# A change to a kernel

A Trainium2 kernel in raw Bass. Each change is traced through the code before it is run; then its result is given, and at the end why.

## The reference

~~~python
import numpy as np
import jax
import jax.numpy as jnp
def _softmax(x, axis=-1):
    return jax.nn.softmax(x, axis=axis)
def _gelu(x):
    return jax.nn.gelu(x, approximate=True)
def _silu(x):
    return jax.nn.silu(x)
def _sigmoid(x):
    return jax.nn.sigmoid(x)
def _layernorm(x, axis=-1, eps=1e-05):
    m = jnp.mean(x, axis=axis, keepdims=True)
    v = jnp.var(x, axis=axis, keepdims=True)
    return (x - m) / jnp.sqrt(v + eps)
def _scatter_add(tgt, idx, src, axis=0):
    return tgt.at[idx].add(src)
def _segment_sum(src, seg, n):
    return jax.ops.segment_sum(src, seg, n)
kernel_name = 'mk_cond_resid_d1_seqx_r8_a8d91d'
def setup_inputs(seed: int=0):
    np.random.seed(seed)
    _w = jnp.asarray
    def _rec_inputs():
        import jax
        import jax.numpy as jnp
        _rk = jax.random.key(seed)
        x = -0.000125 + 0.9999 * jax.random.normal(jax.random.fold_in(_rk, 1), (128, 32, 512), jnp.float32)
        _lenS = 32 - jax.random.randint(jax.random.fold_in(_rk, 7), (128,), 0, max(1, 32 // 4) + 1, jnp.int32)
        _lenS2 = 32 - jax.random.randint(jax.random.fold_in(_rk, 8), (128,), 0, max(1, 32 // 4) + 1, jnp.int32)
        itok_B_3_7 = jax.random.randint(jax.random.fold_in(_rk, 11), (128,), 3, 8, jnp.int32)
        return (x, itok_B_3_7)
    x, itok_B_3_7 = _rec_inputs()
    def _L0_cond_setup():
        import jax, jax.numpy as jnp
        import numpy as np
        MAX_LORAS, OUT, IN = (8, 512, 512)
        B, S = (4, 256)
        key = jax.random.key(seed)
        k1, k2, k3 = jax.random.split(key, 3)
        x = jax.random.normal(k1, (B, S, IN), dtype=jnp.float32)
        weight = jax.random.normal(k2, (MAX_LORAS, OUT, IN), dtype=jnp.float32) * 0.02
        adapter_ids = jax.random.randint(k3, (B,), 0, MAX_LORAS, dtype=jnp.int32)
        return {'x': x, 'weight': weight, 'adapter_ids': adapter_ids}
    _L0_cond_all = _L0_cond_setup()
    _L0_cond_in = {k: v for k, v in _L0_cond_all.items() if k in ('weight',)}
    del _L0_cond_all
    return {'x': x, 'itok_B_3_7': itok_B_3_7, 'L0_cond_weight': _L0_cond_in['weight']}
def reference(x, itok_B_3_7, L0_cond_weight):
    import jax
    import jax.numpy as jnp
    def _L0_cond_ref(x, weight, adapter_ids):
        import jax, jax.numpy as jnp
        import numpy as np
        MAX_LORAS, OUT, IN = (8, 512, 512)
        B, S = (4, 256)
        w = weight[adapter_ids]
        return jnp.einsum('bsi,boi->bso', x, w)
    x = x + _L0_cond_ref(x, L0_cond_weight, itok_B_3_7)
    return x
_drawn_inputs = setup_inputs
def setup_inputs(seed=0):
    import zlib
    import numpy as np
    out = dict(_drawn_inputs(seed))
    spreads = {}
    factors = {}
    for name, (base, spread) in spreads.items():
        noise = np.random.default_rng([zlib.crc32(name.encode()), seed]).standard_normal(out[name].shape)
        drawn = base * np.exp(spread * noise) if base else spread * noise
        out[name] = jnp.asarray(drawn.astype(out[name].dtype))
    for name, factor in factors.items():
        out[name] = (out[name] * factor).astype(out[name].dtype)
    return out
~~~

## The kernel

This version passes the check below. Lines that stand in the diff are not repeated here, as marked.

~~~python
from contextlib import ExitStack
import numpy as np
import concourse.bass as bass
from concourse import mybir
from concourse.alu_op_type import AluOpType as ALU
B, S, D, ADAPTERS = 128, 32, 512, 8
P = 128
# ... lines 8 to 34 stand in the diff
            return ctx.enter_context(nc.sbuf_tensor(name, shape, dt))
        def ps(name, shape, dt):
            return ctx.enter_context(nc.psum_tensor(name, shape, dt))
        def sem(name):
# ... lines 39 to 59 stand in the diff
        ids_i = sb("ids_i", [P, 1], i32)
        is_own = sb("is_own", [P, ADAPTERS], bf16)
        tiles_i = sb("tiles_i", [P, ADAPTERS], i32)
        key = sb("key", [P, ADAPTERS], f32)
        sorted_key = sb("sorted_key", [1, ADAPTERS], i32)
        masked = sb("masked", [P, ADAPTERS], f32)
        own_key = sb("own_key", [P, 1], f32)
        own_rank = sb("own_rank", [P, 1], f32)
# ... lines 68 to 148 stand in the diff
                nc.gpsimd.iota(out_, pattern, base=base, channel_multiplier=per_partition,
                               allow_small_or_imprecise_dtypes=True).then_inc(constants_ready, 1)
            nc.gpsimd.memset(ones[:, :], 1.0).then_inc(constants_ready, 1)
            iota(adapter_no[:, :], [[1, ADAPTERS]], 0, 0)
# ... lines 153 to 246 stand in the diff
            def link(ins):
# ... lines 248 to 269 stand in the diff
            link(nc.vector.tensor_tensor_reduce(out=key[:, :], in0=masked[:, :], in1=tiles_i[:, :], scale=float(SEQS),
                                                scalar=0.0, op0=ALU.mult, op1=ALU.add, accum_out=start_slot[:, 0:1]))
            link(nc.vector.tensor_tensor_reduce(out=key[:, :], in0=earlier_own, in1=is_own[:, :], scale=1.0,
                                                scalar=start_slot[:, 0:1], op0=ALU.mult, op1=ALU.add,
                                                accum_out=slot[:, 0:1]))
# ... lines 275 to 353 stand in the diff
            pe.wait_ge(own_ready, 1)
            nc.tensor.matmul(counts, ones[:, :], is_own[:, :], start=True, stop=True)
# ... lines 356 to 432 stand in the diff
~~~

## The check

Each version is built for the chip and then run in the instruction-level simulator with its race detector on. The run must end, and the outputs must be finite and agree with the reference within bounds. A version can fail by a data race, a semaphore race, a deadlock, NaN or inf, wrong values, a read of memory that it has not written, or a refusal by the build. The simulator fills memory that was never written with NaN and refuses most reads of bytes that still belong to an earlier tile.

## Change 1, to the kernel above

~~~diff
--- before.py
+++ after.py
@@ -8,27 +8,26 @@
 SEQS = P // S
 MIN_TILES = B // SEQS
 MAX_TILES = (B + ADAPTERS * (SEQS - 1)) // SEQS
-UNROLL = 4
-AHEAD = UNROLL
-TABLE = MAX_TILES + AHEAD
+SLOTS = SEQS * MAX_TILES
 CHUNKS = D // P
-Q = 32
-KG = P // Q
-HALVES = 2
-HO = D // HALVES
-QUARTERS = 4
-W_ROUNDS = ADAPTERS - 1
-WARM_UP = 38
-CREDIT = 4
+X_BUFS = 6
+XT_BUFS = 3
+W_BUFS = 3
+OUT_BUFS = 4
+ROUND = MIN_TILES // ADAPTERS
+SP_STORES_FROM = MIN_TILES - ROUND
+FIRST_SLOTS = 4 * SEQS
+WARM_UP = 30
 NO_ROW = B * S
+NO_SEQ = B
+TAIL_SLOTS = SLOTS - SEQS * SP_STORES_FROM
 KEY = ADAPTERS
 MAX_KEY = MIN_TILES * KEY + ADAPTERS - 1
-def routed_adapter_kernel(nc, x, ids, weight, out):
+def routed_adapter_kernel(nc, x_t, ids, w_t, out):
     f32, f32r, bf16, i32 = (mybir.dt.float32, mybir.dt.float32r, mybir.dt.bfloat16, mybir.dt.int32)
     COPY = mybir.ActivationFunctionType.Copy
-    x_rows = x.rearrange("b s d -> (b s) d")
+    SP_ENGINE = mybir.EngineType.SP
     out_rows = out.rearrange("b s d -> (b s) d")
-    weight_v = weight.rearrange("a (h m o) (k i) -> a h k o m i", h=HALVES, o=Q, k=KG)
     ctx = ExitStack()
     with ctx:
         def sb(name, shape, dt):
@@ -39,21 +38,22 @@
             return ctx.enter_context(nc.semaphore(name))
         w_hi = sb("w_hi", [P, ADAPTERS, CHUNKS, D], f32r)
         w_lo = sb("w_lo", [P, ADAPTERS, CHUNKS, D], f32r)
-        w_raw = [sb(f"w_raw{h}", [P, HO // Q, P], f32) for h in range(HALVES)]
-        x_tile = [sb(f"x_tile{s}", [P, D], f32) for s in range(UNROLL)]
-        out_tile = [sb(f"out_tile{s}", [P, D], f32) for s in range(UNROLL)]
-        xt_hi = [sb(f"xt_hi{s}", [P, CHUNKS, P], f32r) for s in range(2)]
-        xt_lo = [sb(f"xt_lo{s}", [P, CHUNKS, P], f32r) for s in range(2)]
-        row_of = sb("row_of", [P, TABLE], i32)
-        row_now = [sb(f"row_now{s}", [P, 2], i32) for s in range(UNROLL)]
-        rank_of_tile = sb("rank_of_tile", [1, TABLE], i32)
-        adapter_of_rank = sb("adapter_of_rank", [1, ADAPTERS], i32)
+        w_raw = [sb(f"w_raw{n}", [P, CHUNKS, D], f32) for n in range(W_BUFS)]
+        x_raw = [sb(f"x_raw{n}", [P, SEQS, CHUNKS, S], f32) for n in range(X_BUFS)]
+        xt_hi = [sb(f"xt_hi{n}", [P, CHUNKS, SEQS, S], f32r) for n in range(XT_BUFS)]
+        xt_lo = [sb(f"xt_lo{n}", [P, CHUNKS, SEQS, S], f32r) for n in range(XT_BUFS)]
+        out_tile = [sb(f"out_tile{n}", [P, D], f32) for n in range(OUT_BUFS)]
+        row_of = sb("row_of", [P, MAX_TILES], i32)
+        seq_of = sb("seq_of", [1, SLOTS], i32)
+        spare = sb("spare", [1, TAIL_SLOTS], f32)
+        seq_to = sb("seq_to", [1, TAIL_SLOTS], i32)
+        rank_of_tile = sb("rank_of_tile", [1, MAX_TILES], i32)
         tile_count = sb("tile_count", [1, 1], i32)
-        identity = sb("identity", [P, P], f32)
+        identity = sb("identity", [P, CHUNKS, P], f32)
         earlier = sb("earlier", [P, P], bf16)
         ones = sb("ones", [P, P], bf16)
         adapter_no = sb("adapter_no", [P, ADAPTERS], f32)
-        slot_no = sb("slot_no", [P, SEQS * TABLE], f32)
+        slot_no = sb("slot_no", [P, SLOTS], f32)
         seq_off = sb("seq_off", [P, P], bf16)
         row_in_seq = sb("row_in_seq", [P, 1], i32)
         row_base = sb("row_base", [P, 1], f32)
@@ -68,81 +68,102 @@
         own_rank_b = sb("own_rank_b", [P, 1], bf16)
         start_slot = sb("start_slot", [P, 1], f32)
         slot = sb("slot", [P, 1], f32)
-        in_slot = sb("in_slot", [P, SEQS * TABLE], bf16)
+        in_slot = sb("in_slot", [P, SLOTS], bf16)
         tiles_f = sb("tiles_f", [1, 1], f32)
         warm = sb("warm", [1, 1], f32)
-        xt_ps = [ps(f"xt_ps{s}", [P, CHUNKS, P], f32) for s in range(2)]
-        w_ps = [ps(f"w_ps{s}", [P, 2, HO], f32) for s in range(2)]
-        out_ps = [ps(f"out_ps{s}", [P, D], f32) for s in range(UNROLL)]
-        w0_ps = [out_ps[0][:, :], out_ps[1][:, :], w_ps[0][:, :, :].rearrange("p c o -> p (c o)"),
-                 w_ps[1][:, :, :].rearrange("p c o -> p (c o)")]
-        route_ps = out_ps[UNROLL - 1]
-        earlier_own = route_ps[:, 0:ADAPTERS]
-        counts = route_ps[:, ADAPTERS:2 * ADAPTERS]
-        seq_of_slot = route_ps[:, 2 * ADAPTERS:2 * ADAPTERS + SEQS * TABLE]
-        rank_sums = out_ps[UNROLL - 2][0:1, 0:TABLE]
+        out_ps = [ps(f"out_ps{n}", [P, D], f32) for n in range(OUT_BUFS)]
+        count_ps = ps("count_ps", [P, 2, ADAPTERS], f32)
+        slot_ps = ps("slot_ps", [P, SLOTS], f32)
+        rank_ps = ps("rank_ps", [1, MAX_TILES], f32)
+        warm_ps = ps("warm_ps", [P, P], f32)
+        counts, earlier_own = count_ps[:, 0, :], count_ps[:, 1, :]
         ids_loaded = sem("ids_loaded")
         constants_ready = sem("constants_ready")
-        buffers_clean = sem("buffers_clean")
+        identity_clean = sem("identity_clean")
         own_ready = sem("own_ready")
         counts_ready = sem("counts_ready")
         ranks_ready = sem("ranks_ready")
         slots_ready = sem("slots_ready")
         slots_summed = sem("slots_summed")
+        seqs_ready = sem("seqs_ready")
         rows_ready = sem("rows_ready")
         tables_ready = sem("tables_ready")
         route_step = sem("route_step")
-        row_copied = sem("row_copied")
-        x_loaded = [sem(f"x_loaded{s}") for s in range(UNROLL)]
-        stored = [sem(f"stored{s}") for s in range(UNROLL)]
-        rank_0_loaded = sem("rank_0_loaded")
-        w_loaded = [sem(f"w_loaded{h}") for h in range(HALVES)]
-        xt_ready = sem("xt_ready")
-        hi_ready = sem("hi_ready")
-        lo_ready = sem("lo_ready")
-        product_ready = sem("product_ready")
-        out_added = sem("out_added")
-        w_turned = sem("w_turned")
+        x_loaded = [sem(f"x_loaded{n}") for n in range(X_BUFS)]
+        w0_loaded = [sem(f"w0_loaded{c}") for c in range(CHUNKS)]
+        w_loaded = [sem(f"w_loaded{n}") for n in range(W_BUFS)]
+        x_hi_ready = sem("x_hi_ready")
+        x_lo_ready = sem("x_lo_ready")
+        w_plus_one = sem("w_plus_one")
         w_hi_ready = sem("w_hi_ready")
         w_lo_ready = sem("w_lo_ready")
-        def done(n):
-            return n + CREDIT
-        def load_rank_0(eng, blocks):
+        product_ready = sem("product_ready")
+        out_copied = sem("out_copied")
+        stored = [sem(f"stored{n}") for n in range(OUT_BUFS)]
+        tail_stored = [sem(f"tail_stored{n}") for n in range(OUT_BUFS)]
+        CONSTANTS = {"ones": 1, "adapter_no": 2, "earlier": 3, "slot_no": 4, "seq_off": 5, "row_in_seq": 6, "identity": 7}
+        def load_rank_0(eng, chunks):
             a = eng.value_load(sorted_key[0:1, 0:1], min_val=0, max_val=MAX_KEY) & (KEY - 1)
-            for n in blocks:
-                eng.dma_start(out_tile[n][:, :], weight[bass.ds(a, 1), n * P:(n + 1) * P, :].rearrange("a o i -> (a o) i")
-                              ).then_inc(rank_0_loaded, 16)
-        CONSTANTS = {"ones": 1, "adapter_no": 2, "earlier": 3, "slot_no": 4, "seq_off": 5, "row_in_seq": 6, "identity": 7}
-        def quarter(w, j, n):
-            u, h = n // 2, n % 2
-            at = w[:, bass.ds(j, 1), 2 * u:2 * u + 2, h * HO:(h + 1) * HO]
-            return at.rearrange("p a c o -> p (a c) o")
+            for c in chunks:
+                eng.dma_start(w_raw[0][:, c, :], w_t[bass.ds(a, 1), :, c, :].rearrange("a p o -> (a p) o")
+                              ).then_inc(w0_loaded[c], 16)
+        def wait_w_loaded(eng, rank, c):
+            if rank == 0:
+                eng.wait_ge(w0_loaded[c], 16)
+            else:
+                loads_into_buffer = rank // W_BUFS + (rank % W_BUFS != 0)
+                eng.wait_ge(w_loaded[rank % W_BUFS], 16 * loads_into_buffer)
+        def weight_steps(t):
+            rank, c = (t - 1) // CHUNKS + 1, (t - 1) % CHUNKS
+            return [(rank, c)] if 1 <= rank < ADAPTERS and t >= 1 else []
+        def conditional(eng, t, tiles):
+            return eng.If(tiles > t)
         block = ctx.enter_context(nc.Block())
         @block.sync
         def _(sp):
             sp.dma_start(ids_i[:, :], ids.rearrange("(b o) -> b o", o=1)).then_inc(ids_loaded, 16)
-            for s in (xt_ready, hi_ready, lo_ready, product_ready, out_added, w_turned, w_hi_ready, w_lo_ready):
-                sp.sem_inc(s, CREDIT)
             sp.wait_ge(ranks_ready, 1)
             load_rank_0(sp, (0, 1))
-            def load_half(h, a, its_key):
-                for k in range(KG):
-                    sp.dma_start(w_raw[h][Q * k:Q * k + Q, :, :],
-                                 weight_v[bass.ds(a, 1), h, k, :, :, :].rearrange("a o m i -> (a o) m i"),
-                                 cond=None if its_key is None else its_key >= KEY).then_inc(w_loaded[h], 16)
-            def adapter(j):
-                return sp.value_load(adapter_of_rank[0:1, bass.ds(j, 1)], min_val=0, max_val=ADAPTERS - 1)
-            sp.wait_ge(ranks_ready, 2)
-            sp.wait_ge(rows_ready, 2)
-            second = adapter(1)
-            for h in range(HALVES):
-                load_half(h, second, None)
-            with sp.Fori(2, ADAPTERS) as j:
-                a = adapter(j)
-                its_key = sp.value_load(sorted_key[0:1, bass.ds(j, 1)], min_val=0, max_val=MAX_KEY)
-                for h in range(HALVES):
-                    sp.wait_ge(w_turned, done(j * QUARTERS - QUARTERS + 3 + h))
-                    load_half(h, a, its_key)
+            def seqs(table, t, highest):
+                _, values = nc.values_load_multi_w_load_instructions(
+                    table[0:1, SEQS * t:SEQS * t + SEQS], engines=[SP_ENGINE], min_val=0, max_val=highest)
+                return values
+            def load_x(t):
+                n = t % X_BUFS
+                if t >= X_BUFS:
+                    sp.wait_ge(x_lo_ready, t - X_BUFS + 1)
+                for m, b in enumerate(seqs(seq_of, t, NO_SEQ)):
+                    sp.dma_start(x_raw[n][:, m, :, :], x_t[bass.ds(b, 1), :, :, :].rearrange("b p c r -> (b p) c r")
+                                 ).then_inc(x_loaded[n], 16)
+            def store(t):
+                n = t % OUT_BUFS
+                values = seqs(seq_to, t - SP_STORES_FROM, B + TAIL_SLOTS - 1)
+                sp.wait_ge(out_copied, t + 1)
+                for m, b in enumerate(values):
+                    sp.dma_start(out[bass.ds(b, 1), :, :].rearrange("b s d -> (b s) d"),
+                                 out_tile[n][S * m:S * m + S, :]).then_inc(tail_stored[n], 16)
+            sp.wait_ge(seqs_ready, 1)
+            for t in range(FIRST_SLOTS // SEQS):
+                load_x(t)
+            sp.wait_ge(seqs_ready, 2)
+            sp.wait_ge(tables_ready, 1)
+            for t in range(FIRST_SLOTS // SEQS, MIN_TILES):
+                load_x(t)
+            tiles = sp.value_load(tile_count[0:1, 0:1], min_val=MIN_TILES, max_val=MAX_TILES)
+            for t in range(SP_STORES_FROM, MAX_TILES):
+                if t + ROUND < MAX_TILES:
+                    with conditional(sp, t + ROUND, tiles):
+                        load_x(t + ROUND)
+                if t < MIN_TILES:
+                    store(t)
+                else:
+                    with conditional(sp, t, tiles):
+                        store(t)
+            for t in range(MIN_TILES - OUT_BUFS, MIN_TILES):
+                sp.wait_ge(tail_stored[t % OUT_BUFS], 16 * SEQS * ((t - SP_STORES_FROM) // OUT_BUFS + 1))
+            for t in range(MIN_TILES, MAX_TILES):
+                with conditional(sp, t, tiles):
+                    sp.wait_ge(tail_stored[t % OUT_BUFS], 16 * SEQS * ((t - SP_STORES_FROM) // OUT_BUFS + 1))
         @block.gpsimd
         def _(pool):
             def iota(out_, pattern, base, per_partition):
@@ -153,94 +174,80 @@
             pool.wait_ge(constants_ready, CONSTANTS["ones"])
             nc.gpsimd.affine_select(out=earlier[:, :], in_=ones[:, :], compare_op=ALU.is_ge, fill=0.0,
                                     base=-1, pattern=[[1, P]], channel_multiplier=-1).then_inc(constants_ready, 1)
-            iota(slot_no[:, :], [[1, SEQS * TABLE]], 0, 0)
+            iota(slot_no[:, :], [[1, SLOTS]], 0, 0)
             iota(seq_off[:, :], [[0, P]], -B, 1)
             nc.gpsimd.iota(row_in_seq[:, :], [[0, 1]], base=0, channel_multiplier=1).then_inc(constants_ready, 1)
-            nc.gpsimd.memset(identity[:, :], 0.0).then_inc(row_copied, 1)
-            pool.wait_ge(row_copied, 1)
-            nc.gpsimd.affine_select(out=identity[:, :], in_=identity[:, :], compare_op=ALU.not_equal, fill=1.0,
-                                    base=0, pattern=[[-1, P]], channel_multiplier=1).then_inc(constants_ready, 1)
-            def gather(s, rows):
+            nc.gpsimd.memset(identity[:, :, :], 0.0).then_inc(identity_clean, 1)
+            pool.wait_ge(identity_clean, 1)
+            nc.gpsimd.affine_select(out=identity[:, :, :], in_=identity[:, :, :], compare_op=ALU.not_equal, fill=1.0,
+                                    base=0, pattern=[[0, CHUNKS], [-1, P]], channel_multiplier=1).then_inc(constants_ready, 1)
+            pool.wait_ge(rows_ready, 1)
+            for t in range(SP_STORES_FROM):
+                n = t % OUT_BUFS
+                pool.wait_ge(out_copied, t + 1)
                 nc.gpsimd.indirect_dma_start(
-                    out=x_tile[s][:, :], out_offset=None, in_=x_rows,
-                    in_offset=bass.IndirectOffsetOnAxis(ap=rows, axis=0),
-                    bounds_check=NO_ROW - 1, oob_is_err=False).then_inc(x_loaded[s], 16)
-            def scatter(s, rows):
-                nc.gpsimd.indirect_dma_start(
-                    out=out_rows, out_offset=bass.IndirectOffsetOnAxis(ap=rows, axis=0),
-                    in_=out_tile[s][:, :], in_offset=None,
-                    bounds_check=NO_ROW - 1, oob_is_err=False).then_inc(stored[s], 16)
-            def take_rows(t, s, round_no):
-                if not (isinstance(round_no, int) and round_no == 0):
-                    pool.wait_ge(stored[s], 16 * round_no)
-                nc.gpsimd.tensor_copy(row_now[s][:, :], row_of[:, bass.ds(t, 2, AHEAD)]).then_inc(row_copied, 1)
-            for s in (2, 3):
-                nc.gpsimd.memset(x_tile[s][:, :], 0.0).then_inc(buffers_clean, 1)
-            pool.wait_ge(rows_ready, 1)
-            pool.wait_ge(buffers_clean, UNROLL)
-            for s in range(UNROLL):
-                gather(s, row_of[:, s:s + 1])
-            pool.wait_ge(rows_ready, 2)
-            take_rows(0, 0, 0)
-            def start_step(t, s, round_no):
-                pool.wait_ge(out_added, done(t + 1))
-                pool.wait_ge(row_copied, t + 2)
-                if not (isinstance(t, int) and t + 1 == MAX_TILES):
-                    take_rows(t + 1, (s + 1) % UNROLL, round_no + (s + 1) // UNROLL)
-            def round_of_steps(r):
-                for s in range(UNROLL):
-                    start_step(r * UNROLL + s, s, r)
-                    gather(s, row_now[s][:, 1:2])
-                    scatter(s, row_now[s][:, 0:1])
-            round_of_steps(0)
-            with pool.Fori(1, W_ROUNDS) as r:
-                round_of_steps(r)
-            tiles = pool.value_load(tile_count[0:1, 0:1], min_val=MIN_TILES, max_val=MAX_TILES)
-            def last_step(t):
-                s = t % UNROLL
-                start_step(t, s, t // UNROLL)
-                if t + AHEAD < MAX_TILES:
-                    with pool.If(tiles > t + AHEAD):
-                        gather(s, row_now[s][:, 1:2])
-                scatter(s, row_now[s][:, 0:1])
-            for t in range(W_ROUNDS * UNROLL, MIN_TILES):
-                last_step(t)
-            for t in range(MIN_TILES, MAX_TILES):
-                with pool.If(tiles > t):
-                    last_step(t)
-            for s in range(UNROLL):
-                pool.wait_ge(stored[s], 16 * ((tiles + (UNROLL - 1 - s)) >> 2))
+                    out=out_rows, out_offset=bass.IndirectOffsetOnAxis(ap=row_of[:, t:t + 1], axis=0),
+                    in_=out_tile[n][:, :], in_offset=None,
+                    bounds_check=NO_ROW - 1, oob_is_err=False).then_inc(stored[n], 16)
+            for n in range(OUT_BUFS):
+                pool.wait_ge(stored[n], 16 * (SP_STORES_FROM // OUT_BUFS))
         @block.scalar
         def _(act):
             act.wait_ge(constants_ready, CONSTANTS["ones"])
             nc.scalar.activation(warm[:, :], ones[0:1, 0:1], COPY)
             act.wait_ge(ranks_ready, 1)
             load_rank_0(act, (2, 3))
-            def split_x(t, s):
-                act.wait_ge(xt_ready, done(t + 1))
-                act.wait_ge(product_ready, done(t - 1))
-                nc.scalar.activation(xt_hi[s % 2][:, :, :], xt_ps[s % 2][:, :, :], COPY).then_inc(hi_ready, 1)
-            def split_weight(j, n):
-                act.wait_ge(w_turned, done(j * QUARTERS + n + 1))
-                nc.scalar.activation(quarter(w_hi, j, n), w_ps[n % 2][:, :, :], COPY).then_inc(w_hi_ready, 1)
-            def split_rank_0(c):
-                act.wait_ge(w_turned, done(c + 1))
-                nc.scalar.activation(w_hi[:, 0, c, :], w0_ps[c], COPY).then_inc(w_hi_ready, 1)
-            split_rank_0(0)
-            split_x(0, 0)
-            split_rank_0(1)
-            split_rank_0(2)
-            split_rank_0(3)
-            with act.Fori(0, W_ROUNDS) as r:
-                for s in range(UNROLL):
-                    split_x(r * UNROLL + s + 1, s + 1)
-                    split_weight(r + 1, s)
-            for t in range(W_ROUNDS * UNROLL + 1, MIN_TILES):
-                split_x(t, t)
+            def load_rank(j):
+                n = j % W_BUFS
+                k = act.value_load(sorted_key[0:1, j:j + 1], min_val=0, max_val=MAX_KEY)
+                if j >= W_BUFS:
+                    act.wait_ge(w_lo_ready, (j - W_BUFS) * CHUNKS + CHUNKS)
+                act.dma_start(w_raw[n][:, :, :], w_t[bass.ds(k & (KEY - 1), 1), :, :, :].rearrange("a p c o -> (a p) c o"),
+                              cond=k >= KEY if j >= W_BUFS else None, max_dma_last_dim=4 * D).then_inc(w_loaded[n], 16)
+            def split_x(t):
+                act.wait_ge(x_loaded[t % X_BUFS], 16 * SEQS * (t // X_BUFS + 1))
+                if t >= XT_BUFS:
+                    act.wait_ge(product_ready, t - XT_BUFS + 1)
+                nc.scalar.activation(xt_hi[t % XT_BUFS][:, :, :, :],
+                                     x_raw[t % X_BUFS][:, :, :, :].rearrange("p m c r -> p c m r"),
+                                     COPY).then_inc(x_hi_ready, 1)
+            def split_weight(j, c):
+                act.wait_ge(w_plus_one, j + CHUNKS if j else c + 1)
+                nc.scalar.activation(w_hi[:, j, c, :], w_raw[j % W_BUFS][:, c, :], COPY).then_inc(w_hi_ready, 1)
+            def copy_out(t):
+                n = t % OUT_BUFS
+                act.wait_ge(product_ready, t + 1)
+                before = t - OUT_BUFS
+                if 0 <= before < SP_STORES_FROM:
+                    act.wait_ge(stored[n], 16 * (before // OUT_BUFS + 1))
+                elif before >= SP_STORES_FROM:
+                    act.wait_ge(tail_stored[n], 16 * SEQS * ((before - SP_STORES_FROM) // OUT_BUFS + 1))
+                nc.scalar.activation(out_tile[n][:, :], out_ps[n][:, :], COPY).then_inc(out_copied, 1)
+            split_weight(0, 0)
+            split_weight(0, 1)
+            split_x(0)
+            split_weight(0, 2)
+            split_weight(0, 3)
+            load_rank(1)
+            split_x(1)
+            load_rank(2)
+            for t in range(MIN_TILES - 2):
+                split_x(t + 2)
+                for j, c in weight_steps(t):
+                    split_weight(j, c)
+                copy_out(t)
+                if t % ROUND == 0 and t // ROUND + 2 < ADAPTERS and t:
+                    load_rank(t // ROUND + 2)
             tiles = act.value_load(tile_count[0:1, 0:1], min_val=MIN_TILES, max_val=MAX_TILES)
-            for t in range(MIN_TILES, MAX_TILES):
-                with act.If(tiles > t):
-                    split_x(t, t)
+            for t in range(MIN_TILES - 2, MAX_TILES):
+                if t + 2 < MAX_TILES:
+                    with conditional(act, t + 2, tiles):
+                        split_x(t + 2)
+                if t < MIN_TILES:
+                    copy_out(t)
+                else:
+                    with conditional(act, t, tiles):
+                        copy_out(t)
         @block.vector
         def _(dve):
             steps = [0]
@@ -248,22 +255,16 @@
                 steps[0] += 1
                 ins.then_inc(route_step, 1)
                 dve.wait_ge(route_step, steps[0])
-            for s in (0, 1):
-                nc.vector.memset(x_tile[s][:, :], 0.0).then_inc(buffers_clean, 1)
-            dve.wait_ge(ids_loaded, 16)
-            dve.wait_ge(constants_ready, CONSTANTS["adapter_no"])
-            nc.vector.tensor_scalar(is_own[:, :], adapter_no[:, :], ids_i[:, 0:1], None, ALU.is_equal).then_inc(own_ready, 1)
             dve.wait_ge(constants_ready, CONSTANTS["row_in_seq"])
             link(nc.vector.tensor_scalar(row_in_seq[:, :], row_in_seq[:, :], S - 1, None, ALU.bitwise_and))
             link(nc.vector.tensor_scalar(row_base[:, :], row_in_seq[:, :], float(NO_ROW), None, ALU.add))
+            dve.wait_ge(ids_loaded, 16)
+            nc.vector.tensor_scalar(is_own[:, :], adapter_no[:, :], ids_i[:, 0:1], None, ALU.is_equal).then_inc(own_ready, 1)
             dve.wait_ge(counts_ready, 1)
             link(nc.vector.tensor_scalar(tiles_i[:, :], counts, 1.0 / SEQS, 0.375, ALU.mult, ALU.add))
             link(nc.vector.scalar_tensor_tensor(out=key[:, :], in0=tiles_i[:, :], scalar=float(KEY),
                                                 in1=adapter_no[:, :], op0=ALU.mult, op1=ALU.add))
             nc.vector.max(sorted_key[0:1, :], key[0:1, :]).then_inc(ranks_ready, 1)
-            dve.wait_ge(ranks_ready, 1)
-            nc.vector.tensor_scalar(adapter_of_rank[0:1, :], sorted_key[0:1, :], KEY - 1, None,
-                                    ALU.bitwise_and).then_inc(ranks_ready, 1)
             link(nc.vector.tensor_tensor_reduce(out=masked[:, :], in0=key[:, :], in1=is_own[:, :], scale=1.0,
                                                 scalar=0.0, op0=ALU.mult, op1=ALU.add, accum_out=own_key[:, 0:1]))
             link(nc.vector.tensor_scalar(masked[:, :], key[:, :], own_key[:, 0:1], None, ALU.is_gt))
@@ -275,79 +276,61 @@
             nc.vector.tensor_scalar(in_slot[:, :], slot_no[:, :], slot[:, 0:1], None, ALU.is_equal).then_inc(slots_ready, 1)
             link(nc.vector.tensor_reduce(out=own_rank[:, :], in_=masked[:, :], axis=mybir.AxisListType.X, op=ALU.add))
             nc.vector.tensor_copy(own_rank_b[:, :], own_rank[:, :]).then_inc(slots_ready, 1)
+            dve.wait_ge(slots_summed, 1)
+            for columns in (slice(0, FIRST_SLOTS), slice(FIRST_SLOTS, SLOTS)):
+                nc.vector.tensor_scalar(seq_of[0:1, columns], slot_ps[0:1, columns], float(NO_SEQ), None,
+                                        ALU.add).then_inc(seqs_ready, 1)
+            tail = slice(SLOTS - TAIL_SLOTS, SLOTS)
+            link(nc.vector.scalar_tensor_tensor(out=spare[0:1, :], in0=slot_ps[0:1, tail], scalar=0.0,
+                                                in1=slot_no[0:1, 0:TAIL_SLOTS], op0=ALU.is_ge, op1=ALU.mult))
+            link(nc.vector.scalar_tensor_tensor(out=seq_to[0:1, :], in0=slot_ps[0:1, tail], scalar=float(B),
+                                                in1=spare[0:1, :], op0=ALU.add, op1=ALU.add))
             link(nc.vector.tensor_reduce(out=tiles_f[0:1, :], in_=tiles_i[0:1, :], axis=mybir.AxisListType.X, op=ALU.add))
             nc.vector.tensor_copy(tile_count[0:1, :], tiles_f[0:1, :]).then_inc(tables_ready, 1)
-            dve.wait_ge(slots_summed, 1)
-            by_place = seq_of_slot.rearrange("p (t m) -> p m t", m=SEQS)
-            for columns in (slice(0, AHEAD), slice(AHEAD, TABLE)):
-                for m in range(SEQS):
-                    rows = slice(S * m, S * m + S)
-                    last = nc.vector.tensor_scalar(row_of[rows, columns], by_place[rows, m, columns], float(S),
-                                                   row_base[rows, 0:1], ALU.mult, ALU.add)
-                last.then_inc(rows_ready, 1)
             dve.wait_ge(slots_summed, 2)
-            nc.vector.tensor_copy(rank_of_tile[0:1, :], rank_sums).then_inc(tables_ready, 1)
-            def split_x(t, s):
-                dve.wait_ge(hi_ready, done(t + 1))
-                nc.vector.tensor_tensor(xt_lo[s % 2][:, :, :], xt_ps[s % 2][:, :, :],
-                                        xt_hi[s % 2][:, :, :].bitcast(f32), ALU.subtract).then_inc(lo_ready, 1)
-            def turn_weight(j, n):
-                u, h = n // 2, n % 2
-                dve.wait_ge(w_loaded[h], j * (16 * KG))
-                dve.wait_ge(w_lo_ready, done(j * QUARTERS + n - 1))
-                nc.vector.transpose(
-                    w_ps[n % 2][:, :, :].rearrange("p c (m o) -> p c m o", o=Q),
-                    w_raw[h][:, :, :].rearrange("p m (q c) -> p c m q", c=CHUNKS)[:, 2 * u:2 * u + 2, :, :]
-                ).then_inc(w_turned, 1)
-            def split_weight(j, n):
-                dve.wait_ge(w_hi_ready, done(j * QUARTERS + n + 1))
-                nc.vector.tensor_tensor(quarter(w_lo, j, n), w_ps[n % 2][:, :, :], quarter(w_hi, j, n).bitcast(f32),
+            nc.vector.tensor_copy(rank_of_tile[0:1, :], rank_ps[0:1, :]).then_inc(tables_ready, 1)
+            def add_one(j, chunks):
+                diagonal = w_raw[j % W_BUFS][:, :, :].rearrange("p c (k o) -> p (c k) o", o=P)[
+                    :, chunks.start * (CHUNKS + 1):(chunks.stop - 1) * (CHUNKS + 1) + 1:CHUNKS + 1, :]
+                for c in range(chunks.start, chunks.stop):
+                    wait_w_loaded(dve, j, c)
+                nc.vector.tensor_tensor(diagonal, diagonal, identity[:, chunks, :], ALU.add).then_inc(w_plus_one, 1)
+            def split_weight(j, c):
+                dve.wait_ge(w_hi_ready, j * CHUNKS + c + 1)
+                nc.vector.tensor_tensor(w_lo[:, j, c, :], w_raw[j % W_BUFS][:, c, :], w_hi[:, j, c, :].bitcast(f32),
                                         ALU.subtract).then_inc(w_lo_ready, 1)
-            def add_x(t, s, round_no):
-                dve.wait_ge(product_ready, done(t + 1))
-                if not (isinstance(round_no, int) and round_no == 0):
-                    dve.wait_ge(stored[s], round_no * 16)
-                nc.vector.tensor_tensor(out_tile[s][:, :], out_ps[s][:, :], x_tile[s][:, :],
-                                        ALU.add).then_inc(out_added, 1)
-            def split_rank_0(c):
-                dve.wait_ge(w_hi_ready, done(c + 1))
-                nc.vector.tensor_tensor(w_lo[:, 0, c, :], w0_ps[c], w_hi[:, 0, c, :].bitcast(f32),
-                                        ALU.subtract).then_inc(w_lo_ready, 1)
-            split_rank_0(0)
-            split_x(0, 0)
-            split_rank_0(1)
-            split_rank_0(2)
-            split_rank_0(3)
-            def round_of_steps(r):
-                for s in range(UNROLL):
-                    if isinstance(r, int) and s == 0:
-                        split_x(1, 1)
-                        turn_weight(1, 0)
-                    else:
-                        turn_weight(r + 1, s)
-                        split_x(r * UNROLL + s + 1, s + 1)
-                    if isinstance(r, int) and s == 0:
-                        add_x(0, 0, 0)
-                        split_weight(1, 0)
-                    else:
-                        split_weight(r + 1, s)
-                        add_x(r * UNROLL + s, s, r)
-            round_of_steps(0)
-            with dve.Fori(1, W_ROUNDS) as r:
-                round_of_steps(r)
+            def split_x(t):
+                dve.wait_ge(x_hi_ready, t + 1)
+                nc.vector.tensor_tensor(xt_lo[t % XT_BUFS][:, :, :, :],
+                                        x_raw[t % X_BUFS][:, :, :, :].rearrange("p m c r -> p c m r"),
+                                        xt_hi[t % XT_BUFS][:, :, :, :].bitcast(f32), ALU.subtract).then_inc(x_lo_ready, 1)
+            dve.wait_ge(constants_ready, CONSTANTS["identity"])
+            add_one(0, slice(0, 1))
+            add_one(0, slice(1, 2))
+            split_weight(0, 0)
+            split_x(0)
+            add_one(0, slice(2, 3))
+            split_weight(0, 1)
+            add_one(0, slice(3, 4))
+            split_weight(0, 2)
+            split_weight(0, 3)
+            by_place = slot_ps[:, :].rearrange("p (t m) -> p m t", m=SEQS)
+            for m in range(SEQS):
+                rows = slice(S * m, S * m + S)
+                last = nc.vector.tensor_scalar(row_of[rows, :], by_place[rows, m, :], float(S),
+                                               row_base[rows, 0:1], ALU.mult, ALU.add)
+            last.then_inc(rows_ready, 1)
+            split_x(1)
+            for t in range(MIN_TILES - 2):
+                split_x(t + 2)
+                for j, c in weight_steps(t):
+                    if c == 0:
+                        add_one(j, slice(0, CHUNKS))
+                    split_weight(j, c)
             tiles = dve.value_load(tile_count[0:1, 0:1], min_val=MIN_TILES, max_val=MAX_TILES)
-            def last_step(t):
-                if t + 1 < MIN_TILES:
-                    split_x(t + 1, t + 1)
-                elif t + 1 < MAX_TILES:
-                    with dve.If(tiles > t + 1):
-                        split_x(t + 1, t + 1)
-                add_x(t, t % UNROLL, t // UNROLL)
-            for t in range(W_ROUNDS * UNROLL, MIN_TILES):
-                last_step(t)
             for t in range(MIN_TILES, MAX_TILES):
-                with dve.If(tiles > t):
-                    last_step(t)
+                with conditional(dve, t, tiles):
+                    split_x(t)
         @block.tensor
         def _(pe):
             pe.wait_ge(constants_ready, CONSTANTS["earlier"])
@@ -356,77 +339,50 @@
             nc.tensor.matmul(earlier_own, earlier[:, :], is_own[:, :], start=True, stop=True).then_inc(counts_ready, 1)
             pe.wait_ge(constants_ready, CONSTANTS["seq_off"])
             pe.wait_ge(slots_ready, 1)
-            nc.tensor.matmul(seq_of_slot, seq_off[:, :], in_slot[:, :], start=True, stop=True).then_inc(slots_summed, 1)
+            nc.tensor.matmul(slot_ps[:, :], seq_off[:, :], in_slot[:, :], start=True, stop=True).then_inc(slots_summed, 1)
             pe.wait_ge(slots_ready, 2)
-            nc.tensor.matmul(rank_sums, own_rank_b[:, :], in_slot[:, :].rearrange("b (t m) -> b m t", m=SEQS)[:, 0, :],
+            nc.tensor.matmul(rank_ps[0:1, :], own_rank_b[:, :], in_slot[:, :].rearrange("b (t m) -> b m t", m=SEQS)[:, 0, :],
                              start=True, stop=True).then_inc(slots_summed, 1)
             for _ in range(WARM_UP):
-                nc.tensor.matmul(out_ps[0][:, 0:P], ones[:, :], earlier[:, :], start=True, stop=True)
-            def transpose_x(t, s, round_no):
-                pe.wait_ge(x_loaded[s], round_no * 16 + 16)
-                pe.wait_ge(lo_ready, done(t - 1))
-                rows = x_tile[s][:, :].rearrange("r (j c) -> r c j", c=CHUNKS)
+                nc.tensor.matmul(warm_ps[:, :], ones[:, :], earlier[:, :], start=True, stop=True)
+            def multiply(t, rank):
+                n, k = t % OUT_BUFS, t % XT_BUFS
+                pe.wait_ge(x_lo_ready, t + 1)
+                if t >= OUT_BUFS:
+                    pe.wait_ge(out_copied, t - OUT_BUFS + 1)
+                if t:
+                    pe.wait_ge(w_lo_ready, rank * CHUNKS + CHUNKS)
                 for c in range(CHUNKS):
-                    last = nc.tensor.transpose(xt_ps[s % 2][:, c, :], rows[:, c, :], identity[:, :])
-                last.then_inc(xt_ready, 1)
-            def multiply(t, s, rank):
-                pe.wait_ge(lo_ready, done(t + 1))
-                pe.wait_ge(out_added, done(t - 3))
-                for c in range(CHUNKS):
-                    if isinstance(rank, int):
-                        pe.wait_ge(w_lo_ready, done(c + 1))
-                    elif c % 2 == 0:
-                        pe.wait_ge(w_lo_ready, done(rank * QUARTERS + c + 2))
-                    for n, (left, right) in enumerate(((xt_hi, w_hi), (xt_lo, w_hi), (xt_hi, w_lo))):
-                        last = nc.tensor.matmul(out_ps[s][:, :], left[s % 2][:, c, :],
+                    if t == 0:
+                        pe.wait_ge(w_lo_ready, c + 1)
+                    for i, (left, right) in enumerate(((xt_hi, w_hi), (xt_hi, w_lo), (xt_lo, w_hi))):
+                        last = nc.tensor.matmul(out_ps[n][:, :], left[k][:, c, :, :].rearrange("p m r -> p (m r)"),
                                                 right[:, bass.ds(rank, 1), c, :].rearrange("p a o -> p (a o)"),
-                                                start=(c == 0 and n == 0), stop=(c == CHUNKS - 1 and n == 2))
+                                                start=(c == 0 and i == 0), stop=(c == CHUNKS - 1 and i == 2))
                 last.then_inc(product_ready, 1)
             def rank_of(t):
-                return pe.value_load(rank_of_tile[0:1, bass.ds(t, 1)], min_val=0, max_val=ADAPTERS - 1)
-            pe.wait_ge(constants_ready, CONSTANTS["identity"])
-            pe.wait_ge(rank_0_loaded, 16 * CHUNKS)
-            for c in range(CHUNKS):
-                for n in range(D // P):
-                    rows = out_tile[n][:, :].rearrange("o (j c) -> o c j", c=CHUNKS)
-                    last = nc.tensor.transpose(w0_ps[c][:, n * P:(n + 1) * P], rows[:, c, :], identity[:, :])
-                last.then_inc(w_turned, 1)
-                if c == 0:
-                    transpose_x(0, 0, 0)
+                return pe.value_load(rank_of_tile[0:1, t:t + 1], min_val=0, max_val=ADAPTERS - 1)
+            multiply(0, 0)
             pe.wait_ge(tables_ready, 2)
-            def round_of_steps(r):
-                for s in range(UNROLL):
-                    t = r * UNROLL + s
-                    rank = 0 if isinstance(t, int) and t == 0 else rank_of(t)
-                    transpose_x(t + 1, (s + 1) % UNROLL, r + (s + 1) // UNROLL)
-                    multiply(t, s, rank)
-            round_of_steps(0)
-            with pe.Fori(1, W_ROUNDS) as r:
-                round_of_steps(r)
+            for t in range(1, MIN_TILES):
+                multiply(t, rank_of(t))
             tiles = pe.value_load(tile_count[0:1, 0:1], min_val=MIN_TILES, max_val=MAX_TILES)
-            def last_step(t):
-                rank = rank_of(t)
-                if t + 1 < MIN_TILES:
-                    transpose_x(t + 1, (t + 1) % UNROLL, (t + 1) // UNROLL)
-                elif t + 1 < MAX_TILES:
-                    with pe.If(tiles > t + 1):
-                        transpose_x(t + 1, (t + 1) % UNROLL, (t + 1) // UNROLL)
-                multiply(t, t % UNROLL, rank)
-            for t in range(W_ROUNDS * UNROLL, MIN_TILES):
-                last_step(t)
             for t in range(MIN_TILES, MAX_TILES):
-                with pe.If(tiles > t):
-                    last_step(t)
+                with conditional(pe, t, tiles):
+                    multiply(t, rank_of(t))
 def kernel(**inputs):
     import concourse.bacc as bacc
     from concourse.bass_utils import run_bass_kernel_spmd
+    x = np.asarray(inputs["x"])
+    weight = np.asarray(inputs["L0_cond_weight"])
+    x_t = np.zeros((B + 1, P, CHUNKS, S), x.dtype)
+    x_t[:B] = x.reshape(B, S, CHUNKS, P).transpose(0, 3, 2, 1)
+    w_t = np.ascontiguousarray(weight.reshape(ADAPTERS, D, CHUNKS, P).transpose(0, 3, 2, 1))
+    arrays = {"in_x": x_t, "in_ids": np.ascontiguousarray(inputs["itok_B_3_7"]), "in_weight": w_t}
     nc = bacc.Bacc("TRN2", target_bir_lowering=False, num_devices=1)
-    arrays, args = {}, []
-    for name in ("x", "itok_B_3_7", "L0_cond_weight"):
-        a = np.ascontiguousarray(inputs[name])
-        arrays[f"in_{name}"] = a
-        args.append(nc.dram_tensor(f"in_{name}", a.shape, mybir.dt.from_np(a.dtype), kind="ExternalInput").ap())
-    out = nc.dram_tensor("out", (B, S, D), mybir.dt.float32, kind="ExternalOutput").ap()
+    args = [nc.dram_tensor(name, a.shape, mybir.dt.from_np(a.dtype), kind="ExternalInput").ap()
+            for name, a in arrays.items()]
+    out = nc.dram_tensor("out", (B + TAIL_SLOTS, S, D), mybir.dt.float32, kind="ExternalOutput").ap()
     routed_adapter_kernel(nc, *args, out)
     result = run_bass_kernel_spmd(nc, [arrays], core_ids=[0])
-    return result.results[0]["out"]
+    return np.asarray(result.results[0]["out"])[:B]
~~~

### Trace

1. Hunks in order.
- Constants: `SEQS`=4, `MIN_TILES`=32, `MAX_TILES`=(128+24)//4=38, `SLOTS`=152, `ROUND`=4, `SP_STORES_FROM`=28, `FIRST_SLOTS`=16, `TAIL_SLOTS`=152−112=40.
- SBUF: `w_raw`×3, `x_raw`×6, `xt_hi`/`xt_lo`×3, `out_tile`×4, `seq_of`, `spare`, `seq_to`, `identity` [P,4,P].
- PSUM and semaphores: `out_ps`×4, `count_ps`, `slot_ps`, `rank_ps`, `warm_ps`; `CREDIT` goes; `w0_loaded`, `w_plus_one`, `tail_stored`, `out_copied` are new.
- Sync: loads x per sequence by register index, stores tiles 28 and up.
- GpSimd: identity in four chunks, scatters tiles 0..27.
- Scalar: `load_rank`, `split_x`, `split_weight`, `copy_out`.
- Vector, two hunks: `is_own` moves down; `seq_of`, `seq_to`, `add_one`, lo splits, `row_of`.
- Tensor: no transposes; `multiply(t, rank)`.
- Host: pre-transposed `x_t` with a zero row 128, `w_t`, `out` with 168 rows.

2. Space. SBUF per partition: `w_hi`+`w_lo` 2×65536=131072; `w_raw` 3×8192=24576; `x_raw` 6×2048=12288; `xt` 6×2048=12288; `out_tile` 8192; `identity` 2048; small tensors about 3500. The total is about 194000 bytes. The Trainium skill, page "SBUF — State Buffer", gives about 208 KiB usable, 212992 bytes, so the margin is some 18 KiB. PSUM: 4+4=8 tensors, none above 2048 bytes; `count_ps` 64, `slot_ps` 608, `rank_ps` 152, `warm_ps` 512 bytes. Eight banks suffice if each takes one. Whether the allocator packs the small ones into a shared bank is not in the printed lines.

3. Does the moved `is_own` still wait for `adapter_no`? It follows `dve.wait_ge(constants_ready, CONSTANTS["row_in_seq"])`, value 6, above `adapter_no`'s 2. The GpSimd increments still number 7 in the order of `CONSTANTS`. `ids_loaded` 16 precedes it directly.

4. Indices. `seq_off` is p−128, so `slot_ps` holds b−128 for a filled slot and 0 for an empty one. `seq_of` = b or 128; `x_t` has 129 rows, row 128 zero. `spare` = (value ≥ 0)×j, nonzero only on empty slots; `seq_to` = b, or 128+j ≤ 167, inside 168 rows and unique per slot. `store(t)` reads `seq_to` at 4(t−28), matching `tail` starting at slot 112. `row_of` = value×32 + row + 4096; empty slots give ≥4096 and are dropped by `bounds_check=NO_ROW - 1`. The result is cut by `[:B]`.

5. Residual. `w_t[a,p,c,o]` = W[a,o,c·128+p]; the diagonal needs o = c·128+p, so block k=c, index 5c in `(c k)`. For `slice(0,4)` the slice is 0:16:5 = 0,5,10,15; for `slice(2,3)` it is 10:11. Adding `identity` there yields x + xWᵀ. Both inputs start at partition 0.

6. Table publication. DVE writes `seq_to` under `link`, then `tile_count` increments `tables_ready` to 1; Sync waits `tables_ready` 1 before `store` and the `tile_count` load. PE waits 2 before `rank_of`. Scalar loads `tile_count` with no wait on `tables_ready`: is it ordered? `copy_out(29)` waited `product_ready` 30, raised by PE after its wait on 2, which orders it. GpSimd waits `rows_ready` 1, attached to the last `row_of` write, as in the earlier loop.

7. x ring. `x_loaded[n]` rises 64 per tile; Scalar waits 64×(t//6+1): t=0 →64, t=6 →128, t=37 →448 on n=1. Can tile t+6's DMAs help fill tile t's count? `load_x(6)` waits `x_lo_ready` 1, which follows `x_hi_ready` 1, which follows the wait on 64. Each slot has one tile in flight. `xt_hi[t%3]` is rewritten after `product_ready` t−2; DVE's `xt_lo` write inherits that through `x_hi_ready` t+1.

8. Weight ring. `w_plus_one` reaches 1..4 for rank 0, 4+j for rank j, matching `j + CHUNKS if j else c + 1`. `wait_w_loaded`: rank 1 →16 on buffer 1, rank 3 →16 on buffer 0, rank 4 →32, rank 6 →32 on buffer 0, rank 7 →48 on buffer 1. All agree with the loads, as rank 0 uses `w0_loaded`. `load_rank(j)` waits `w_lo_ready` (j−2)×4, all reads of rank j−3. Issue points: t=4→3, 8→4, up to t=20→7; t=24 gives 8 and is skipped. `weight_steps` splits rank j at t=4j−3..4j, so rank 3, loaded at t=4, is used at t=9. Ranks 5..7 have key<8 (ids are 3..7) and skip the DMA; `add_one` then works on earlier finite data that no tile uses. The removed `load_half` counted skipped `cond` DMAs in its waits too; how the builder increments on a skip is not printed.

9. Can the PE wait on weights close a cycle? `multiply(t)` needs `w_lo_ready` 4·rank+4, produced at step t'=4·rank. Scalar runs `split_weight` before `copy_out(t')`, and `split_x(t'+2)` needs `product_ready` t', tiles 0..t'−1. So tile t must have rank ≤ t/4. Ranks sort by descending tile count, and the total is ≥32 over 8, so the top r ranks hold at least 4r tiles and rank r starts at t ≥ 4r. Equality works: step 4r needs only tiles below 4r. At start, Scalar's `split_x(0)` needs `seq_of`, written by DVE before its first `add_one`; `split_weight(0,2)` needs `add_one(0,2:3)`, behind DVE's `split_x(0)`, which Scalar has already fed.

10. Output ring. `copy_out(t)` waits `stored[n]` 16×(before//4+1): t=4 →16, t=31 →112, equal to the final GpSimd wait 16×7. For t=32, before=28, `tail_stored[0]` 64; t=37, before=33, 128 on n=1. `multiply(t)` waits `out_copied` t−3, so PE never writes the bank Scalar reads. `tail_stored` waits are full counts with one tile in flight per slot.

11. Sync tail order. Tiles 0..31 load first; `load_x(31)` needs `x_lo_ready` 26, which depends only on GpSimd stores. At t=28, `load_x(32)` needs 27, then `store(28)` needs `out_copied` 29, which needs x up to tile 30. Scalar's t=30 runs `split_x(32)` (loaded) and `copy_out(30)`; t=32 needs x34, loaded before `store(30)`, and `store(28)`, already issued. `load_x(37)` at t=33 needs `x_lo_ready` 32. Conditionals on all engines use `tiles > t`, so counts stay contiguous. No cycle appears.

12. Operands. `xt_hi[k][:, c]` is contiguous 128 columns as [SEQS,S], row m·32+r, matching `out_tile[n][S*m:S*m+S]`. The rearranged `x_raw` has three free dims. `scalar_tensor_tensor` takes one PSUM input and one SBUF input; the Trainium skill, page "PSUM — Partial Sum Buffer", allows one PSUM tensor input. `slot_ps` is read by DVE only after `slots_summed` 1, while PE writes `rank_ps` and `warm_ps`, separate tensors. Unrolled `value_load`s (about 38 on PE, over 150 values on Sync) need registers; the Trainium skill does not say how many are available or how they are freed.

13. Weighing. No printed line gives a certain fault. Possible ones, in order: a build refusal over registers or `max_dma_last_dim`, then a bank conflict if small PSUM tensors share a bank. The riskiest new access is the reload of `w_raw[j%3]`, closed by `act.wait_ge(w_lo_ready, (j - W_BUFS) * CHUNKS + CHUNKS)`. The forecast is a pass.

Verdict before the run: it passes the check (chance of passing: 62 in 100).

### Result

The version passed the check. It also gave the right result on a Trainium2 chip.

## Why change 1 passed

A near version failed with a data race:

~~~text
RaceCondition: Single-core race (core 0)
WRITE(out) without proper synchronization with prior op WRITE(out) that updates tail_stored1 to 96, but this WRITE only waited on tail_stored1 >= 64. Both are SDMA packets (numbered per (queue, engine) ring, over the whole run, in the order their producers registered them): prior is packets on HWDGE queue of SP (qSPDynamicHW) engines 0,1,2,3,4,5,6,7,8,9,10,11,12,13,14,15 (#160 on engine 0); current is packets on HWDGE queue of SP (qSPDynamicHW) engines 0,1,2,3,4,5,6,7,8,9,10,11,12,13,14,15 (#161 on engine 0): same ring (engine 0), but no packet from #160 up to (not including) #161 carries DMB  [cut]
[cut]
~~~

From that version to this one (the hunks that bear on the fault; 2 others are left out):

~~~diff
--- before.py
+++ after.py
@@ -21,4 +21,5 @@
 NO_ROW = B * S
 NO_SEQ = B
+TAIL_SLOTS = SLOTS - SEQS * SP_STORES_FROM
 KEY = ADAPTERS
 MAX_KEY = MIN_TILES * KEY + ADAPTERS - 1
@@ -45,4 +46,6 @@
         row_of = sb("row_of", [P, MAX_TILES], i32)
         seq_of = sb("seq_of", [1, SLOTS], i32)
+        spare = sb("spare", [1, TAIL_SLOTS], f32)
+        seq_to = sb("seq_to", [1, TAIL_SLOTS], i32)
         rank_of_tile = sb("rank_of_tile", [1, MAX_TILES], i32)
         tile_count = sb("tile_count", [1, 1], i32)
@@ -122,7 +125,7 @@
             sp.wait_ge(ranks_ready, 1)
             load_rank_0(sp, (0, 1))
-            def seqs(t):
+            def seqs(table, t, highest):
                 _, values = nc.values_load_multi_w_load_instructions(
-                    seq_of[0:1, SEQS * t:SEQS * t + SEQS], engines=[SP_ENGINE], min_val=0, max_val=NO_SEQ)
+                    table[0:1, SEQS * t:SEQS * t + SEQS], engines=[SP_ENGINE], min_val=0, max_val=highest)
                 return values
             def load_x(t):
@@ -130,10 +133,10 @@
                 if t >= X_BUFS:
                     sp.wait_ge(x_lo_ready, t - X_BUFS + 1)
-                for m, b in enumerate(seqs(t)):
+                for m, b in enumerate(seqs(seq_of, t, NO_SEQ)):
                     sp.dma_start(x_raw[n][:, m, :, :], x_t[bass.ds(b, 1), :, :, :].rearrange("b p c r -> (b p) c r")
                                  ).then_inc(x_loaded[n], 16)
             def store(t):
                 n = t % OUT_BUFS
-                values = seqs(t)
+                values = seqs(seq_to, t - SP_STORES_FROM, B + TAIL_SLOTS - 1)
                 sp.wait_ge(out_copied, t + 1)
                 for m, b in enumerate(values):
@@ -283,4 +281,9 @@
                 nc.vector.tensor_scalar(seq_of[0:1, columns], slot_ps[0:1, columns], float(NO_SEQ), None,
                                         ALU.add).then_inc(seqs_ready, 1)
+            tail = slice(SLOTS - TAIL_SLOTS, SLOTS)
+            link(nc.vector.scalar_tensor_tensor(out=spare[0:1, :], in0=slot_ps[0:1, tail], scalar=0.0,
+                                                in1=slot_no[0:1, 0:TAIL_SLOTS], op0=ALU.is_ge, op1=ALU.mult))
+            link(nc.vector.scalar_tensor_tensor(out=seq_to[0:1, :], in0=slot_ps[0:1, tail], scalar=float(B),
+                                                in1=spare[0:1, :], op0=ALU.add, op1=ALU.add))
             link(nc.vector.tensor_reduce(out=tiles_f[0:1, :], in_=tiles_i[0:1, :], axis=mybir.AxisListType.X, op=ALU.add))
             nc.vector.tensor_copy(tile_count[0:1, :], tiles_f[0:1, :]).then_inc(tables_ready, 1)
@@ -380,5 +383,5 @@
     args = [nc.dram_tensor(name, a.shape, mybir.dt.from_np(a.dtype), kind="ExternalInput").ap()
             for name, a in arrays.items()]
-    out = nc.dram_tensor("out", (B + 1, S, D), mybir.dt.float32, kind="ExternalOutput").ap()
+    out = nc.dram_tensor("out", (B + TAIL_SLOTS, S, D), mybir.dt.float32, kind="ExternalOutput").ap()
     routed_adapter_kernel(nc, *args, out)
     result = run_bass_kernel_spmd(nc, [arrays], core_ids=[0])
~~~

The weak place is `store(t)` on Sync: four DMAs per tile into `out[bass.ds(b, 1), :, :]`, issued with no wait between them. In the near version `values = seqs(t)` read `seq_of`, which holds `NO_SEQ` = 128 for every empty slot, and `out` had `B + 1` rows. Every empty slot that `store(t)` stored therefore wrote row 128.

The message names two WRITE(out) on the SP queue, packets #160 and #161: the prior raises `tail_stored1` to 96, the later waited only on 64. With 64 per tile, 96 is the second DMA of the second tail tile on n=1, t=33. Filled slots name distinct rows, so two stores can meet only at row 128: both writes come from empty slots, in consecutive packets. The deciding rule stands in the message and in the Trainium skill, page "DMA: Bandwidth & Descriptors": DMAs on one queue start in order, but their writes are not ordered without a semaphore wait.

The same `store` DMAs remain in the passing version, protected by distinct destinations. `spare` is j on an empty slot and 0 on a filled one, so `seq_to` is b or 128+j, at most 167. `out` has `B + TAIL_SLOTS` = 168 rows, and `[:B]` drops the extra ones. Row 128 was discarded in the near version too, so harm on a chip is unlikely (not run).

The trace in hindsight. Step 4 decided it: `seq_to` is b or 128+j, unique per slot, within 168 rows. Step 8 holds because adapters 0..2 have no tiles, so their keys are below 8 and take ranks 5..7. Step 9 holds because the waits ahead of the last weight split of rank r reach `product_ready` 4r, tiles 0..4r−1. Steps 2, 8 and 12 left builder behaviour open. The pass settles the register count, `max_dma_last_dim`, the increment on a skipped `cond` DMA and, in the simulator, bank sharing. Step 13 named the `w_raw` reload as riskiest, while the near version failed at the tail stores.

To carry over. When an indirect scatter that drops out-of-range rows is replaced by register-addressed DMAs with a dummy destination, check that no two DMAs in flight name the same row, padding slots included; one queue does not order their writes.
